# A change to a kernel

A Trainium2 kernel in Tile for eight cores. Each change is traced through the code before it is run; then its result is given, and at the end why.

## The inputs

From the reference program:

~~~python
kernel_name = 'mk_flamingo_gated_d2_seqx_r4_bf2016'
~~~

The reference program's inputs, by name, type and shape, before any split over the cores:

~~~text
x: bfloat16 [16, 256, 256]
ctx_1024: bfloat16 [16, 77, 256]
mask_BxSxS2_ff0: bfloat16 [16, 256, 77]
g_xattn: bfloat16 [2]
g_ffn: bfloat16 [2]
L0_xattn_w_q: bfloat16 [256, 256]
L0_xattn_b_q: bfloat16 [256]
L0_xattn_w_kv: bfloat16 [256, 512]
L0_xattn_b_kv: bfloat16 [512]
L0_xattn_w_out: bfloat16 [256, 256]
L0_xattn_b_out: bfloat16 [256]
L0_ffn_w1: bfloat16 [8, 256, 1024]
L0_ffn_b1: bfloat16 [8, 1024]
L0_ffn_w2: bfloat16 [8, 1024, 256]
L0_ffn_b2: bfloat16 [8, 256]
L0_ffn_wr: bfloat16 [256, 8]
L0_ffn_br: bfloat16 [8]
L1_xattn_wq_kernel: bfloat16 [256, 256]
L1_xattn_wq_bias: bfloat16 [256]
L1_xattn_wk_kernel: bfloat16 [256, 256]
L1_xattn_wk_bias: bfloat16 [256]
L1_xattn_wv_kernel: bfloat16 [256, 256]
L1_xattn_wv_bias: bfloat16 [256]
L1_ffn_Wg: bfloat16 [256, 8]
L1_ffn_bg: bfloat16 [8]
L1_ffn_W1: bfloat16 [8, 256, 256]
L1_ffn_b1: bfloat16 [8, 256]
L1_ffn_W2: bfloat16 [8, 256, 256]
L1_ffn_b2: bfloat16 [8, 256]
~~~

## The kernel

This version passes the check below. Parts that the changes do not touch are left out, as marked.

~~~python
import numpy as np
import concourse.bass as bass
import concourse.tile as tile
from concourse import mybir
from concourse.libnrt import PhysicalAddress, get_dma_mask_from_physical, logical_to_physical_core_id
F32 = mybir.dt.float32
BF = mybir.dt.bfloat16
F16 = mybir.dt.float16
I32 = mybir.dt.int32
U32 = mybir.dt.uint32
AF = mybir.ActivationFunctionType
OP = mybir.AluOpType
AX = mybir.AxisListType
ET = mybir.EngineType
ALL = ("core_a", "core_b", "hbm")
Z = 77
LNEXP = "natural_log_exp_and_others"
E = 8
def input_shard_spec():
    return {
        "x": (ALL, None, None),
        "ctx_1024": (ALL, None, None),
        "mask_BxSxS2_ff0": (ALL, None, None),
    }
def _bf(a):
    import ml_dtypes
    return np.ascontiguousarray(a).astype(ml_dtypes.bfloat16)
def _consts():
    p = np.arange(128)
    ident = np.eye(128)
# ... lines 31 to 37 left out
    big = -1e12
# ... lines 39 to 41 left out
    sgn = np.tile(np.where(np.arange(8) < 4, 1.0, -1.0)[None, :], (128, 1))
    top = np.zeros((128, 8))
    top[0, 4:] = -255
    parts = (("ident", ident), ("orow", np.tile(onerow, (1, 2))), ("m_sz", m_sz), ("_", np.zeros((128, 1))), ("m_zs", m_zs), ("ones", ones), ("tri", tri), ("sgn", sgn), ("top", top))
# ... lines 46 to 56 left out
    cf = np.zeros((128, 16), np.float32)
# ... lines 58 to 61 left out
    return _bf(cb), off, _bf(kr), cf, np.tile(np.arange(512, dtype=np.float16)[None, :], (128, 1)), _bf(hmx)
def kernel(tc, ins, outs, dbg=None):
# ... lines 64 to 71 left out
    with tc.sbuf_pool(name="cst", bufs=1) as cst, tc.sbuf_pool(name="wk", bufs=1) as wk, tc.psum_pool(name="ps", bufs=1) as ps:
        def big(shape=(128, 1024), dt=F32):
            return ps.tile(list(shape), dt, name="big", tag="big", bufs=2)
        def sm(shape=(128, 512), dt=F32):
            return ps.tile(list(shape), dt, name="sm", tag="sm", bufs=2)
        def acc(shape=(128, 512), dt=F32):
            return ps.tile(list(shape), dt, name="acc", tag="acc", bufs=2)
        RB1, RB2 = 0, 64
        rr = "(k p) f -> p k f"
        x = cst.tile([128, 4, 256], BF, name="x")
        nhalf = cst.tile([128, 2], F32, name="nhalf")
        eps = cst.tile([128, 1], F32, name="eps")
        rw = cst.tile([128, 4 * 288 + 3 * 256 + 16], BF, name="rw")
        wz = cst.tile([128, 128], BF, name="wz")
# ... lines 86 to 92 left out
        cb = cst.tile([128, cb_np.shape[1]], BF, name="cb")
        ctx = cst.tile([Z, 2, 256], BF, name="ctx")
# ... lines 95 to 97 left out
        wt = cst.tile([128, 2], F32, name="wt")
        wqp = [cst.tile([128, 2, 288], BF, name=f"wqp{i}") for i in range(2)]
        wkp = [cst.tile([128, 2, 288], BF, name=f"wkp{i}") for i in range(2)]
        wv = [cst.tile([128, 2, 256], BF, name=f"wv{i}") for i in range(2)]
        rows = cst.tile([128, 128], BF, name="rows")
# ... lines 103 to 109 left out
        nc.vector.memset(rw[:, 576:1936], 0.0)
        nc.vector.memset(rows[:], 0.0)
        nc.gpsimd.dma_start(out=wkp[0][:, :, 0:256], in_=ins["L0_xattn_w_kv"][:, 0:256].rearrange(rr, p=128))
        def brow(eng, ap, dst):
            eng.dma_start(out=dst[0:1, 0:256], in_=ap.unsqueeze(0))
        brow(nc.scalar, ins["L0_xattn_b_kv"][0:256], bqk[1])
        nc.scalar.dma_start(out=wqp[0][:, :, 0:256], in_=ins["L0_xattn_w_q"][:, :].rearrange(rr, p=128))
        nc.sync.dma_start(out=x[:, 2:4, :], in_=xv[:, 2:4, :])
        hmx = cst.tile([96, 6, 2 * Z], BF, name="hmx")
        nc.sync.dma_start(out=hmx[:], in_=d_hmx[:, :].rearrange("p (j z) -> p j z", j=6))
        nc.scalar.preload_act_table_set(LNEXP)
        brow(nc.sync, ins["L0_xattn_b_q"][:], bqk[0])
        nc.gpsimd.dma_start(out=wv[0][:], in_=ins["L0_xattn_w_kv"][:, 256:512].rearrange(rr, p=128))
        kbd = [cst.tile([112, 3, 6 if i == 0 else 3, 2, Z], BF, name=f"kbd{i}") for i in range(2)]
        nc.sync.dma_start(out=kbd[0][96:112], in_=d_kr[0])
        nc.sync.dma_start(out=cb[:, 384:], in_=d_cb[:, 384:])
        brow(nc.sync, ins["L0_xattn_b_kv"][256:512], bvb[0])
        msk = cst.tile([128, 4, Z], BF, name="msk")
        gg = cst.tile([128, 4], BF, name="gg")
        nc.sync.dma_start(out=gg[:, 0:2], in_=ins["g_xattn"][:].partition_broadcast(128))
        nc.sync.dma_start(out=gg[:, 2:4], in_=ins["g_ffn"][:].partition_broadcast(128))
        wout = cst.tile([128, 2, 256], BF, name="wout")
# ... lines 132 to 138 left out
        cf = cst.tile([128, 16], F32, name="cf")
        nc.sync.dma_start(out=cf[:], in_=d_cf[:, :])
        startup.__exit__(None, None, None)
        def c(name):
            o, w = cof[name]
            return cb[:, o:o + w]
        ident = c("ident")
        w1 = [cst.tile([128, 2, 1024], BF, name=f"w1_{e}", tag=f"wa{e}") for e in range(E)]
        w2 = [cst.tile([128, 8, 256], BF, name=f"w2_{e}") for e in range(E)]
        wrt = [cst.tile([128, 2, 8], BF, name=f"wrt{i}") for i in range(2)]
        io = cst.tile([128, 512], F16, name="io")
        v1 = cst.tile([128, E, 2, 256], BF, name="v1")
        v2 = cst.tile([128, E, 2, 256], BF, name="v2")
        bw = cst.tile([128, 2, 256], BF, name="bw")
        xs1 = [cst.tile([128, 2, 258], BF, name=f"xs1_{b}") for b in range(2)]
        oh1 = [cst.tile([128, 2, 258], BF, name=f"oh1_{b}") for b in range(2)]
        yE_all = cst.tile([128, 4, 2, 512], BF, name="yE")
        yE4 = [yE_all[:, e] for e in range(4)]
        yE = yE4 + yE4
        xE4 = [cst.tile([128, 2, 512], BF, name=f"xE{e}") for e in range(4)]
        xE = xE4 + xE4
        xs = cst.tile([128, 2, 1024], BF, name="xs")
        ys = cst.tile([128, 2, 1024], BF, name="ys")
        def late_loads():
            nc.sync.dma_start(out=rows[RB1:RB1 + 64, :], in_=ins["L0_ffn_b1"][:, :].rearrange("e (i c) -> (e i) c", c=128))
            nc.sync.dma_start(out=rows[RB2:RB2 + 16, :], in_=ins["L0_ffn_b2"][:, :].rearrange("e (i c) -> (e i) c", c=128))
            brow(nc.sync, ins["L1_xattn_wq_bias"][:], bqk[2])
            nc.sync.dma_start(out=wrt[0][:], in_=ins["L0_ffn_wr"][:, :].rearrange(rr, p=128))
            nc.sync.dma_start(out=brt[0][0:1, :], in_=ins["L0_ffn_br"][:].unsqueeze(0))
            nc.sync.dma_start(out=io[:], in_=d_io[:, :])
            nc.sync.dma_start(out=wqp[1][:, :, 0:256], in_=ins["L1_xattn_wq_kernel"][:, :].rearrange(rr, p=128))
            nc.sync.dma_start(out=kbd[1][96:112], in_=d_kr[1, :, :, 0:3])
            for e in range(E):
                nc.sync.dma_start(out=w1[e][:], in_=ins["L0_ffn_w1"][e].rearrange(rr, p=128))
                nc.sync.dma_start(out=w2[e][:], in_=ins["L0_ffn_w2"][e].rearrange(rr, p=128))
            nc.sync.dma_start(out=wrt[1][:], in_=ins["L1_ffn_Wg"][:, :].rearrange(rr, p=128))
            nc.sync.dma_start(out=brt[1][0:1, :], in_=ins["L1_ffn_bg"][:].unsqueeze(0))
            nc.sync.dma_start(out=bw[0:8, 1, :], in_=ins["L1_ffn_b2"][:, :])
            nc.sync.dma_start(out=v1[:], in_=ins["L1_ffn_W1"][:, :, :].rearrange("e (k p) f -> p e k f", p=128))
            nc.sync.dma_start(out=v2[:], in_=ins["L1_ffn_W2"][:, :, :].rearrange("e (k p) f -> p e k f", p=128))
        def late_fills(after):
            for buf, w in ((yE_all[:].rearrange("p e k n -> p (e k n)"), 4096), (xs[:, 0, 512:1024], 512), (xs[:, 1, 512:1024], 512), (bw[:, 0, :], 256)):
                n = w // 256
                v = buf.rearrange("p (n w) -> p n w", n=n)
                nc.gpsimd.tensor_copy(v[:, :, 0:1], after.unsqueeze(1).broadcast_to([128, n, 1]))
                for j in range(n):
                    nc.gpsimd.memset(v[:, j, :], 0.0)
            nc.sync.dma_start(out=bw[0:8, 0, :], in_=ins["L1_ffn_b1"][:, :])
            for b in range(2):
                nc.gpsimd.memset(xs1[b][:, :, 0:1], 0.0)
                nc.gpsimd.memset(xs1[b][:, :, 257:258], 0.0)
                nc.gpsimd.memset(oh1[b][:, 0, :], 0.0)
        tg = cst.tile([128, 4], F32, name="tg")
        nc.gpsimd.memset(kbd[1][0:96].rearrange("p g j b z -> p (g j b z)"), 0.0)
        bTb = cst.tile([128, 64], F32, name="bTb")
        def bias_cols2():
            pT = sm([128, 128])
            nc.tensor.matmul(pT[:, 0:96], lhsT=rows[:], rhs=ident[:, 0:96], start=True, stop=True)
            nc.vector.tensor_copy(bTb[:, 0:16], pT[:, 64:80])
            nc.vector.tensor_copy(bTb[:, 16:48].rearrange("p (a c) -> p a c", c=2), pT[:, 0:64].rearrange("p (a c) -> p a c", c=4)[:, :, 2:4])
        def warm(n, rhs, lhs=None, pool=None):
            pw = (pool or acc)()
            for _ in range(n):
                nc.tensor.matmul(pw[:, 0:rhs.shape[1]], lhsT=ident if lhs is None else lhs, rhs=rhs, start=True, stop=True, skip_group_check=True)
        def warm_table(fn, src):
            nc.scalar.activation(wt[0:src.shape[0], 0:1], src, fn)
        inv = float(1.0 / np.sqrt(32.0))
        ctxT = cst.tile([128, 2, 2, Z], BF, name="ctxT")
        warm(24, wz[:], wz[:])
        for b in range(2):
            p = sm([128, 2, 128], BF)
            for k in range(2):
                nc.tensor.transpose(p[:, k, 0:Z], ctx[:, b, k * 128:(k + 1) * 128], ident[0:Z, 0:Z])
            nc.scalar.activation(ctxT[:, :, b, :], p[:, :, 0:Z], AF.Identity)
        va = [cst.tile([Z, 2, 16 if i == 0 else 8, 17 if i == 0 else 33], BF, name=f"va{i}") for i in range(2)]
        def prep_k(i, pool, kts):
            d = 16 if i == 0 else 32
            hg = 96 // d
            for g in range(3):
                if i == 0 or g == 0:
                    pp = (sm if i == 0 and g == 2 else pool)()
                p = pp[:, 0:2 * Z] if i == 0 else pp[:, g * 2 * Z:(g + 1) * 2 * Z]
                for k in range(2):
                    nc.tensor.matmul(p[0:96, :], lhsT=wkp[i][:, k, g * 96:(g + 1) * 96], rhs=ctxT[:, k, :, :].rearrange("p b z -> p (b z)"), start=k == 0, stop=False)
                nc.tensor.matmul(p[0:96, :], lhsT=bqk[2 * i + 1][:, g * 96:(g + 1) * 96], rhs=c("orow")[:, 0:2 * Z], start=False, stop=True)
                nh = min(hg, 256 // d - g * hg)
                if i == 0:
                    kt = wk.tile([96, 2 * Z], BF, name="kt", bufs=3)
                    nc.scalar.activation(kt[:], p[0:96, :], AF.Identity)
                    kts.append((kt, nh))
                    yield
            if i == 1:
                for g in range(3):
                    for j in range(min(hg, 8 - g * hg)):
                        nc.scalar.activation(kbd[i][32 * j:32 * j + 32, g, j].rearrange("p b z -> p (b z)"), pp[32 * j:32 * j + 32, g * 2 * Z:(g + 1) * 2 * Z], AF.Identity)
                yield
        def split_k(eng, kts, g):
            kt, nh = kts[g]
            eng.tensor_tensor(
                out=kbd[0][0:96, g, 0:nh].rearrange("p j b z -> p j (b z)"),
                in0=kt[:].unsqueeze(1).broadcast_to([96, nh, 2 * Z]), in1=hmx[:, 0:nh, :], op=OP.mult)
        def prep_v(i, pool):
            d = 16 if i == 0 else 32
            nc.gpsimd.memset(va[i][:, :, :, d:d + 1], 1.0)
            p = pool()
            for b in range(2):
                o = p[0:Z, b * 256:(b + 1) * 256]
                for k in range(2):
                    nc.tensor.matmul(o, lhsT=ctxT[:, k, b, :], rhs=wv[i][:, k, :], start=k == 0, stop=False, skip_group_check=True)
                nc.tensor.matmul(o, lhsT=c("orow")[:, 0:Z], rhs=bvb[i], start=False, stop=True, skip_group_check=True)
            pv = p[0:Z, 0:512].rearrange("z (b h d) -> z b h d", b=2, d=d)
            if i == 0:
# ... lines 251 to 253 left out
        def ln_stats(xin, b, pool=False, order=(0, 1)):
            mv = wk.tile([128, 2, 2], F32, name="mv", bufs=3)
            sts = [wk.tile([128, 6], F32, name="st", bufs=4) for _ in range(2)]
            for t in order:
                nc.vector.bn_stats(sts[t][:], xin[:, 2 * b + t, :])
            for t in range(2):
                nc.vector.bn_aggr(mv[:, t, :], sts[t][:])
            rs = wk.tile([128, 2], F32, name="rs", bufs=3)
            ve = wk.tile([128, 2], F32, name="ve", bufs=3)
            if pool:
                nc.vector.tensor_scalar(ve[:].unsqueeze(2), mv[:, :, 1:2], 1e-5, None, OP.add)
                nc.gpsimd.tensor_tensor(rs[:], ve[:], nhalf[:], OP.pow)
            else:
                nc.scalar.activation(ve[:].unsqueeze(2), mv[:, :, 1:2], AF.Ln, bias=eps[:])
                nc.scalar.activation(rs[:], ve[:], AF.Exp, scale=-0.5)
            return mv, rs
        def ln_norm(xin, b, xn, o, mv, rs):
            for t in range(2):
                nc.vector.tensor_scalar(xn[:, o + t, :], xin[:, 2 * b + t, :], mv[:, t, 0:1], rs[:, t:t + 1], OP.subtract, OP.mult)
        def ln_out(xn, xnT, o, dve, pool=None):
            p = (pool or sm)([128, 2, 256], BF)
            for t in range(2):
                for k in range(2):
                    nc.tensor.transpose(p[:, k, t * 128:(t + 1) * 128], xn[:, o + t, k * 128:(k + 1) * 128], ident)
            if dve:
                nc.vector.tensor_copy(xnT[:, :, o * 128:o * 128 + 256], p[:])
            else:
                nc.scalar.activation(xnT[:, :, o * 128:o * 128 + 256], p[:], AF.Identity)
        lastp = {}
        def attention(i, xin, xout, b):
            H = 16 if i == 0 else 8
            d = 256 // H
            hg = 96 // d
            xn = wk.tile([128, 2, 256], BF, name="xa", bufs=2)
            xnT = wk.tile([128, 2, 256], BF, name="xaT", bufs=2)
            mv, rs = ln_stats(xin, b, i == 0)
            nm = wk.tile([128, 2, 112], BF, name="nm", bufs=2)
# ... lines 291 to 296 left out
            qa = wk.tile([112, 3, 256], BF, name="qa", bufs=2)
            swap = i == 1 and b == 1
            early = i == 1 and b == 0
            def query(g):
                p = acc() if (g < 2 if swap else g == 2) else sm()
                for k in range(2):
                    nc.tensor.matmul(p[0:96, 0:256], lhsT=wqp[i][:, k, g * 96:(g + 1) * 96], rhs=xnT[:, k, :], start=k == 0, stop=False)
                nc.tensor.matmul(p[0:96, 0:256], lhsT=bqk[2 * i][:, g * 96:(g + 1) * 96], rhs=c("orow"), start=False, stop=True)
                if (g == 2 if swap else early and g == 1):
                    nc.vector.tensor_scalar(qa[0:96, g, :], p[0:96, 0:256], inv, None, OP.mult)
                else:
                    nc.scalar.activation(qa[0:96, g, :], p[0:96, 0:256], AF.Identity, scale=1.0 if i == 0 else inv)
# ... lines 309 to 315 left out
            def scores(o, g, nh, tt):
                masked = i == 1 or tt == 0
                nc.tensor.matmul(o, lhsT=qa[0:96, g, tt * 128:(tt + 1) * 128], rhs=kbd[i][0:96, g, 0:nh, b, :], start=True, stop=not masked)
                if masked:
                    m = c("m_sz") if i == 0 else msk1[:, 2 * b + tt, :]
                    nc.tensor.matmul(o, lhsT=ident, rhs=m.unsqueeze(1).broadcast_to([128, nh, Z]), start=False, stop=True)
# ... lines 322 to 359 left out
            pt = wk.tile([Z, H, 256], BF, name="pt", tag="pt", bufs=2)
# ... lines 361 to 375 left out
            ao = wk.tile([128, 2, 256], BF, name="ao", bufs=2)
            pvs, rcs = [], {}
            def weigh(tt):
                p = acc()
                pv = p[:, 0:H * (d + 1)].rearrange("p (h e) -> p h e", e=d + 1)
                for h in range(H):
                    nc.tensor.matmul(pv[:, h, :], lhsT=pt[:, h, tt * 128:(tt + 1) * 128], rhs=va[i][:, b, h, :], start=True, stop=True, skip_group_check=True)
                pvs.append(pv)
            def scale(tt):
                pv, t = pvs[tt], 2 * b + tt
                if i == 0 or tt == 0:
                    for u in ((tt,) if i == 0 else (0, 1)):
                        rcs[u] = wk.tile([128, 16], F32, name="rc", bufs=4)
                        nc.vector.reciprocal(rcs[u][:, 0:H].unsqueeze(2), pvs[u][:, :, d:d + 1])
                rc = rcs[tt]
                if i == 0:
                    nc.vector.tensor_tensor(ao[:, tt, :].rearrange("p (h d) -> p h d", d=d), pv[:, :, 0:d], rc[:, 0:H].unsqueeze(2).broadcast_to([128, H, d]), OP.mult)
                else:
                    af = wk.tile([128, 256], F32, name="af", bufs=2)
                    nc.vector.tensor_tensor(af[:].rearrange("p (h d) -> p h d", d=d), pv[:, :, 0:d], rc[:, 0:H].unsqueeze(2).broadcast_to([128, H, d]), OP.mult)
                    (nc.vector if tt else nc.gpsimd).tensor_tensor(xout[:, t, :], af[:], xin[:, t, :], OP.add)
            weigh(0)
            yield "V0"
            if b == 0 and i == 0:
                scale(0)
                yield "W0"
# ... lines 402 to 408 left out
            if i == 0:
                pp = sm([128, 2, 2, 128], BF)
                for tt in range(2):
                    for k in range(2):
                        nc.tensor.transpose(pp[:, tt, k, :], ao[:, tt, k * 128:(k + 1) * 128], ident)
                aoT = wk.tile([128, 2, 2, 128], BF, name="aoT", bufs=2)
                nc.vector.tensor_copy(aoT[:], pp[:])
                po = sm([128, 2, 256])
                for tt in range(2):
                    nc.tensor.matmul(po[:, tt, :], lhsT=c("orow")[:, 0:128], rhs=bo, start=tt == 0, stop=False, skip_group_check=True)
                yield "P"
                for tt in range(2):
                    for k in range(2):
                        nc.tensor.matmul(po[:, tt, :], lhsT=aoT[:, tt, k, :], rhs=wout[:, k, :], start=False, stop=k == 1, skip_group_check=True)
                yield "G"
                sl = slice(2 * b, 2 * b + 2)
                nc.vector.scalar_tensor_tensor(out=xout[:, sl, :], in0=po[:], scalar=tg[:, 0:1], in1=xin[:, sl, :], op0=OP.mult, op1=OP.add)
            yield "F"
        def route(i, b, xnT, m8, ix, o):
            pl = sm([128, 2, 8])
            for t in range(2):
                u = o + t
                for k in range(2):
                    nc.tensor.matmul(pl[:, t, :], lhsT=xnT[:, k, u * 128:(u + 1) * 128], rhs=wrt[i][:, k, :], start=k == 0, stop=False)
                nc.tensor.matmul(pl[:, t, :], lhsT=c("orow")[:, 0:128], rhs=brt[i], start=False, stop=True)
            for t in range(2):
                nc.vector.max(m8[:, 2 * b + t, :], pl[:, t, :])
                nc.vector.max_index(ix[:, 2 * b + t, :], m8[:, 2 * b + t, :], pl[:, t, :])
        def moe1(xin, xout, b):
            xn = wk.tile([128, 2, 256], BF, name="xa", bufs=2)
            xnT = wk.tile([128, 2, 256], BF, name="xaT", bufs=2)
            m8 = wk.tile([128, 4, 8], F32, name="m8", bufs=2)
            ix = wk.tile([128, 4, 8], U32, name="ix", bufs=2)
            sel = wk.tile([128, 2, 24], BF, name="sel1", bufs=2)
            slot = wk.tile([128, 2], F32, name="slot1", bufs=2)
            late = cst.tile([128, 8, 256], BF, name=f"late{b}", tag=f"wa{4 + b}")
            perm, permT, ys1, ysT = (late[:, 2 * j:2 * j + 2, :] for j in range(4))
            ohS, ohT = oh1[b][:, 0, :], oh1[b][0:8, 1, 1:257]
            h = wk.tile([128, 2, 258], BF, name="h1", bufs=2)
            xs = xs1[b]
            sl = slice(2 * b, 2 * b + 2)
            v = {}
            def stats():
                v["mv"], v["rs"] = ln_stats(xin, b, True, (1, 0))
            def norm():
                ln_norm(xin, b, xn, 0, v["mv"], v["rs"])
            def trans():
                ln_out(xn, xnT, 0, b == 1)
            def routes():
                route(1, b, xnT, m8, ix, 0)
            def places():
                iob = cf[:, 0:8].unsqueeze(1).broadcast_to([128, 2, 8])
                ixb = ix[:, sl, 0:1].broadcast_to([128, 2, 8])
                nc.vector.tensor_tensor(sel[:, :, 8:16], iob, ixb, OP.is_equal)
                nc.vector.tensor_tensor(sel[:, :, 0:4], iob[:, :, 0:4], ixb[:, :, 0:4], OP.is_gt)
                nc.vector.tensor_tensor(sel[:, :, 4:8], ixb[:, :, 4:8], iob[:, :, 4:8], OP.is_gt)
                nc.vector.tensor_tensor(sel[:, :, 16:24], sel[:, :, 8:16], c("sgn").unsqueeze(1).broadcast_to([128, 2, 8]), OP.mult)
                pc = sm([128, 8])
                for t in range(2):
                    for j in range(2):
                        nc.tensor.matmul(pc[:], lhsT=c("ones"), rhs=sel[:, t, 8 * j:8 * j + 8], start=t + j == 0, stop=t + j == 2)
                cnt = wk.tile([128, 8], I32, name="cnt1", bufs=2)
                nc.vector.tensor_scalar(cnt[:], pc[:], 1.0, None, OP.add)
                pr = sm([128, 2, 8])
                for t in range(2):
                    nc.tensor.matmul(pr[:], lhsT=c("ones"), rhs=sel[:, t, 0:8].unsqueeze(1).broadcast_to([128, 2, 8]), start=t == 0, stop=False, skip_group_check=True)
                nc.tensor.matmul(pr[:, 1, :], lhsT=c("ones"), rhs=sel[:, 0, 8:16], start=False, stop=False, skip_group_check=True)
                nc.tensor.matmul(pr[:], lhsT=c("orow")[:, 0:128], rhs=c("top").unsqueeze(1).broadcast_to([128, 2, 8]), start=False, stop=False, skip_group_check=True)
                nc.tensor.matmul(pr[:], lhsT=c("tri"), rhs=sel[:, :, 8:16], start=False, stop=True, skip_group_check=True)
                v["cnt"], v["pr"] = cnt, pr
            def slots():
                pos = wk.tile([128, 2, 8], F32, name="pos1", bufs=2)
                nc.vector.tensor_tensor(pos[:], v["pr"][:], sel[:, :, 16:24], OP.mult)
                nc.vector.tensor_reduce(slot[:], pos[:], AX.X, OP.add)
            def perms():
                for t in range(2):
                    nc.vector.tensor_scalar(perm[:, t, :], io[:, 0:256], slot[:, t:t + 1], None, OP.is_equal)
                sl16 = wk.tile([128, 2], BF, name="sl1", bufs=2)
                nc.gpsimd.tensor_copy(sl16[:], slot[:])
                v["sl"] = sl16
            def loads():
                _, cv = nc.values_load_multi_w_load_instructions(v["cnt"][0:1, 0:8], engines=(ET.PE,), min_val=1, max_val=257, skip_runtime_bounds_check_because="prefix counts over 256 tokens, plus 1")
                one = (1, 1)
                for e in range(0, E, 4):
                    nc.tensor.move_shape([nc.tensor.shape_register(8 * b + e + j) for j in range(4)], [[(1 if e == 0 else -1, cv[e + j]), one, one, one] for j in range(4)])
            def sort():
                for k in range(2):
                    p = acc([128, 256])
                    for t in range(2):
                        nc.tensor.matmul(p[:], lhsT=xn[:, t, k * 128:(k + 1) * 128], rhs=perm[:, t, :], start=t == 0, stop=t == 1)
                    if k:
                        nc.scalar.activation(xs[:, 1, 1:257], p[:], AF.Identity)
                    else:
                        nc.vector.tensor_copy(xs[:, 0, 1:257], p[:])
                p = big([128, 2, 256])
                for t in range(2):
                    nc.tensor.matmul(p[0:8, 0, :], lhsT=sel[:, t, 8:16], rhs=perm[:, t, :], start=t == 0, stop=t == 1, skip_group_check=True)
                for t in range(2):
                    nc.tensor.matmul(p[0:8, 1, t * 128:(t + 1) * 128], lhsT=sel[:, t, 8:16], rhs=ident, start=True, stop=True, skip_group_check=True)
                nc.scalar.activation(oh1[b][0:8, :, 1:257], p[0:8], AF.Identity)
            def lists():
                p = sm([128, 2, 128])
                for t in range(2):
                    nc.tensor.matmul(p[:, t, :], lhsT=v["sl"][:, t:t + 1].broadcast_to([128, 128]), rhs=ident, start=True, stop=True, skip_group_check=True)
                slb = wk.tile([128, 256], F16, name="slb1", bufs=2)
                nc.scalar.activation(slb[:], p[:].rearrange("p t s -> p (t s)"), AF.Identity)
                for q in range(2):
                    nc.gpsimd.tensor_scalar(permT[:, q, :], slb[:], cf[:, 8 + q:9 + q], None, OP.is_equal)
            def experts(o, w, cols, src, bias):
                for e in (3, 2, 1, 0, 4, 5, 6, 7):
                    sp = nc.tensor.shape_register(8 * b + e)
                    turn = (lambda a: a) if e < 4 else (lambda a: a[:, ::-1])
                    for k in range(2):
                        nc.tensor.matmul(turn(o[:, 0:258]).shape_from_register(sp), lhsT=w[:, e, k, cols], rhs=turn(src[:, k, :]).shape_from_register(sp), start=k == 0, stop=k == 1 and not bias, skip_group_check=True)
                    if bias:
                        nc.tensor.matmul(turn(o[:, 0:258]).shape_from_register(sp), lhsT=bw[:, 0, cols], rhs=turn(ohS).shape_from_register(sp), start=False, stop=True, skip_group_check=True)
            def up(it):
                ph = big()
                experts(ph, v1, slice(it * 128, it * 128 + 128), xs, True)
                nc.scalar.activation(h[:, it, :], ph[:, 0:258], AF.Gelu)
            def down(f):
                py = acc()
                experts(py, v2, slice(f * 128, f * 128 + 128), h, False)
                nc.scalar.activation(ys1[:, f, :], py[:, 1:257], AF.Identity)
            def turned():
                p = sm([128, 2, 2, 128], BF)
                for f in range(2):
                    for q in range(2):
                        nc.tensor.transpose(p[:, q, f, :], ys1[:, f, q * 128:(q + 1) * 128], ident)
                nc.vector.tensor_copy(ysT, p[:].rearrange("p q f c -> p q (f c)"))
            def finish(t):
                y = sm([128, 256])
                for q in range(2):
                    nc.tensor.matmul(y[:], lhsT=permT[:, q, t * 128:(t + 1) * 128], rhs=ysT[:, q, :], start=q == 0, stop=False)
                nc.tensor.matmul(y[:], lhsT=ohT[:, t * 128:(t + 1) * 128], rhs=bw[0:8, 1, :], start=False, stop=True)
                nc.vector.scalar_tensor_tensor(out=xout[2 * b + t][:], in0=y[:], scalar=tg[:, 3:4], in1=xin[:, 2 * b + t, :], op0=OP.mult, op1=OP.add)
            st = {"S": stats, "N": norm, "T": trans, "R": routes, "A": places, "B": slots, "P": perms, "L": loads, "X": sort, "I": lists, "V": turned}
            for q in range(2):
                st[f"U{q}"] = lambda q=q: up(q)
                st[f"D{q}"] = lambda q=q: down(q)
                st[f"Y{q}"] = lambda q=q: finish(q)
            return st
        def moe0_in(xin, b, st):
            if b == 0:
                st["xn"] = wk.tile([128, 4, 256], BF, name="xn", bufs=1)
                st["xnT"] = wk.tile([128, 2, 512], BF, name="xnT", bufs=2)
                st["m8"] = wk.tile([128, 4, 8], F32, name="m8", bufs=2)
                st["ix"] = wk.tile([128, 4, 8], U32, name="ix", bufs=2)
            mv, rs = ln_stats(xin, b)
            st["rs"] = rs[:, 0:1]
            yield "S"
            ln_norm(xin, b, st["xn"], 2 * b, mv, rs)
            yield "N"
            ln_out(st["xn"], st["xnT"], 2 * b, b == 1)
            yield "T"
            route(0, b, st["xnT"], st["m8"], st["ix"], 2 * b)
            yield "R"
        def moe0(xin, xout, stt):
            nit = 8
            xn, m8, ix = stt["xn"], stt["m8"], stt["ix"]
            sel = wk.tile([128, 4, 16], BF, name="sel", bufs=2)
            iob = cf[:, 0:8].unsqueeze(1).broadcast_to([128, 4, 8])
            ixb = ix[:, :, 0:1].broadcast_to([128, 4, 8])
            nc.vector.tensor_tensor(sel[:, :, 0:8], iob, ixb, OP.is_gt)
            nc.vector.tensor_tensor(sel[:, :, 8:16], iob, ixb, OP.is_equal)
            gs = wk.tile([128, 4], F32, name="gs", bufs=2)
            gd = wk.tile([128, 4], F32, name="gd")
            nc.vector.tensor_tensor(gd[:].unsqueeze(2), m8[:, :, 1:2], m8[:, :, 0:1], OP.subtract)
            nc.scalar.activation(gd[:], gd[:], AF.Exp)
            warm_table(AF.Gelu, gd[:, 0:1])
            pc = sm([128, 512])
            for t in range(4):
                nc.tensor.matmul(pc[:, 0:16], lhsT=c("ones"), rhs=sel[:, t, :], start=t == 0, stop=t == 3)
            cnt = wk.tile([128, 16], I32, name="cnt", bufs=2)
# ... lines 583 to 590 left out
            pos = wk.tile([128, 4, 8], F32, name="pos", bufs=2)
            nc.vector.tensor_tensor(pos[:], pr[:], sel[:, :, 8:16], OP.mult)
            slot = wk.tile([128, 4], F32, name="slot", bufs=2)
            nc.vector.tensor_reduce(slot[:], pos[:], AX.X, OP.add)
            sl16 = wk.tile([128, 4], F16, name="sl16", bufs=2)
            nc.vector.tensor_copy(sl16[:], slot[:])
            perm = wk.tile([128, 4, 512], BF, name="perm", tag="perm", bufs=1)
# ... lines 598 to 606 left out
            gi = wk.tile([128, 4], F32, name="gi")
# ... lines 608 to 613 left out
            def window(e):
                eng = nc.vector if e < 4 else nc.gpsimd
                eng.tensor_copy(xE[e][:], xs[:, :, bass.ds(ov[e], 512)])
# ... lines 617 to 622 left out
            for e in range(0, E, 4):
                nc.vector.move_shape([nc.vector.shape_register(e + j) for j in range(4)], [[(1, cv[e + j]), one, one, one] for j in range(4)])
            def up(e, hT):
                sp, sz = nc.tensor.shape_register(2 * e), nc.tensor.shape_register(2 * e + 1)
                sa, sa2 = nc.scalar.shape_register(2 * e), nc.scalar.shape_register(2 * e + 1)
                def mm(o, it, start):
                    for k in range(2):
                        nc.tensor.matmul(o.shape_from_register(sp), lhsT=w1[e][:, k, it * 128:(it + 1) * 128], rhs=(xE[e][:, k, :] if e else xs[:, k, 0:512]).shape_from_register(sp), start=start and k == 0, stop=k == 1)
                for i4 in range(0, nit, 4):
                    pb = big((128, 2, 512))
                    for j in range(2):
                        r = RB1 + e * nit + i4 + j
                        nc.tensor.matmul(pb[:, j, :].shape_from_register(sp), lhsT=rows[:], rhs=ident[:, r:r + 1].broadcast_to([128, 512]).shape_from_register(sz), start=True, stop=False)
                        mm(pb[:, j, :], i4 + j, False)
                    nc.scalar.activation(hT[:, i4:i4 + 2, :].shape_from_register(sa2), pb[:].shape_from_register(sa2), AF.Gelu)
                    yield
                    for j in (2, 3):
                        p1 = sm()
                        mm(p1[:], i4 + j, True)
                        nc.scalar.activation(hT[:, i4 + j, :].shape_from_register(sa), p1[:].shape_from_register(sa), AF.Gelu, bias=bTb[:, 14 + e * 4 + i4 // 2 + j:15 + e * 4 + i4 // 2 + j])
                        yield
            def down(e, hT):
                sp, sv = nc.tensor.shape_register(2 * e), nc.vector.shape_register(e)
                for f in range(2):
                    py = acc()
                    for it in range(nit):
                        nc.tensor.matmul(py[:].shape_from_register(sp), lhsT=w2[e][:, it, f * 128:(f + 1) * 128], rhs=hT[:, it, :].shape_from_register(sp), start=it == 0, stop=it == nit - 1)
                        if it == nit // 2 - 1:
                            yield
                    nc.vector.tensor_scalar((yE[e][:, f, :] if e else ys[:, f, 0:512]).shape_from_register(sv), py[:].shape_from_register(sv), bTb[:, e * 2 + f:e * 2 + f + 1], None, OP.add)
                    yield
                if e:
                    nc.vector.tensor_copy(ys[:, :, bass.ds(ov[e], 512)], yE[e])
                yield
            hTs = [wk.tile([128, nit, 512], BF, name="hT", tag="pt", bufs=2)]
# ... lines 658 to 664 left out
            slb = wk.tile([128, 512], F16, name="slb", bufs=1)
            nc.vector.tensor_copy(slb[:], p[:])
            permT = wk.tile([128, 4, 512], BF, name="permT", bufs=1)
            for q in range(4):
                nc.vector.tensor_scalar(permT[:, q, :], slb[:], cf[:, 8 + q:9 + q], None, OP.is_equal)
            for e in range(E):
                dn = down(e, hTs[e])
                if e + 1 < E:
                    if e + 4 < E:
                        window(e + 4)
                    hTs.append(wk.tile([128, nit, 512], BF, name="hT", tag="pt", bufs=2))
# ... lines 676 to 682 left out
            ysT = wk.tile([128, 4, 256], BF, name="ysT", tag="perm", bufs=1)
# ... lines 684 to 705 left out
        def steps(*gens):
            for g in gens:
                next(g, None)
        def run(gens, text):
            for w in text.split():
                g = gens[int(w[0])]
                got = g[w[1:]]() or w[1:] if isinstance(g, dict) else next(g)
                assert got == w[1:], (w, got)
        x1 = cst.tile([128, 4, 256], F32, name="x1", tag="xr", bufs=2)
        msk1 = cst.tile([128, 4, Z], BF, name="msk1")
        mskT = cst.tile([Z, 2, 256], BF, name="mskT")
        def prep_m():
            nc.gpsimd.tensor_scalar(msk1[:], msk[:], -1e9, None, OP.mult)
            p = big([128, 2, 256], BF)
            for b in range(2):
                for t in range(2):
                    nc.tensor.transpose(p[0:Z, b, t * 128:(t + 1) * 128], msk1[:, 2 * b + t, :], ident)
            nc.scalar.activation(mskT[:], p[0:Z], AF.Identity)
        ag = (attention(0, x, x1, 0), attention(0, x, x1, 1))
        with tc.manual_schedule(engines={ET.DVE, ET.Activation, ET.PE, ET.Pool}):
            run(ag, "0S 0N")
            warm(5, wz[:], wz[:])
            kts = []
            k0 = prep_k(0, acc, kts)
            steps(k0, k0)
            warm(3, wz[:], wz[:])
            run(ag, "0T")
            steps(k0)
            warm(4, wz[:], wz[:])
            split_k(nc.vector, kts, 0)
            run(ag, "1S")
            split_k(nc.gpsimd, kts, 2)
            run(ag, "0q0 0q1 0Q")
            split_k(nc.vector, kts, 1)
            run(ag, "1N")
            run(ag, "0C 1T 0D 1q0 1q1 1Q 0M 1C1 0E1 1C2 0E2 1C3 1C4 0E3 1C5 1D 1M")
            prep_v(0, sm)
            nc.scalar.activation(tg[:], gg[:], AF.Exp, scale=2.0)
            nc.vector.tensor_scalar(tg[:], tg[:], 1.0, None, OP.add)
            nc.vector.reciprocal(tg[:], tg[:])
            nc.vector.tensor_scalar(tg[:], tg[:], -2.0, 1.0, OP.mult, OP.add)
            run(ag, "0E4 1E1 1E2 0V0 0W0 1E3 0V1 0W1 1E4")
            late_loads()
            st0 = {}
            ag += (moe0_in(x1, 0, st0), moe0_in(x1, 1, st0))
            run(ag, "0P 0G 0F 1V0 1V1 1W0 1W1 2S 1P 1G 2N 1F 2T 3S 2R")
            for _ in prep_k(1, big, None):
                pass
            prep_v(1, big)
            run(ag, "3N 3T")
            prep_m()
            warm(3, ident)
            bias_cols2()
            run(ag, "3R")
            warm(10, ident)
            x2 = cst.tile([128, 4, 256], F32, name="x2", tag="xr", bufs=2)
            g0 = moe0(x1, x2, st0)
            next(g0)
        late_fills(st0["rs"])
        if dbg is not None:
            nc.gpsimd.dma_start(out=dbg["x1"][:, :, :].rearrange("t p f -> p t f"), in_=x1[:])
        next(g0)
        x3 = cst.tile([128, 4, 256], F32, name="x3", tag="xr", bufs=2)
        mine = [cst.tile([128, 256], BF, name=f"mine{t}") for t in range(4)]
        every = [cst.tile([128, 7, 256], BF, name=f"every{t}", tag=f"wa{t}") for t in range(4)]
        with tc.collective(replica_groups=[list(range(8))], shared_outs=[v[:] for v in every], sems=4) as cc:
            with tc.manual_schedule(engines={ET.DVE, ET.Activation, ET.PE, ET.Pool}):
                ag = (attention(1, x2, x3, 0), attention(1, x2, x3, 1), moe1(x3, mine, 0), moe1(x3, mine, 1))
                wide = c("orow")
                next(g0)
                run(ag, "0S")
                next(g0)
                wide = c("orow")
                run(ag, "0N 0T 0q0 1S 0q1 1N 0C 0Q 1T 0D 1q0 0M 1q1 1C1 0E1 0E2 1C2 1Q 1C3 1C4 1C5 1D 0V0 0V1 1M")
                warm(6, wide, pool=big)
                run(ag, "0W0 0W1 1E1 2S 1E2 2N 2T 1V0 1V1 1W0 1W1")
                warm_table(AF.Gelu, lastp[1][0:Z, 7, 255:256])
                run(ag, "3S 2R")
                warm(10, wide, pool=big)
                run(ag, "2A 3N 2B 3T 2L 2P 3R 2X 3A 2U0 3B 3P 3X 3L 2U1 2D0 3U0 2D1 3U1 2I 3I 3D0 3D1 2V 2Y0 2Y1 3V 3Y0 3Y1")
            if dbg is not None:
                nc.gpsimd.dma_start(out=dbg["x2"][:, :, :].rearrange("t p f -> p t f"), in_=x2[:])
                nc.gpsimd.dma_start(out=dbg["x3"][:, :, :].rearrange("t p f -> p t f"), in_=x3[:])
            for arm in tc.SwitchCoreId([ET.Pool, ET.SP]):
                par = arm.node_id_4
                first = arm.logical - arm.logical % 8
                phys = [logical_to_physical_core_id(first % 128 + r, par, trn_type="TRN2") for r in range(8)]
                rank = arm.logical % 8
                if rank:
                    pa = PhysicalAddress.from_phys(phys[0], node_id=par)
                    for t in range(4):
                        cc.remote_dma(every[t][:, rank - 1, :], mine[t][:], remote_sem=cc.sems[t], pid=pa.pnc, routing_id=pa.rid, dma_engine_mask=get_dma_mask_from_physical(phys[rank], phys[0]))
                else:
                    cc.wait_entry_barrier(synchronizes=[v[:] for v in every])
                    inc = sum(bin(get_dma_mask_from_physical(phys[r], phys[0])).count("1") for r in range(1, 8))
                    ov = out[:, :, :].rearrange("(r b) (t p) f -> p r b t f", r=8, p=128)
                    for t in range(4):
                        if t == 2:
                            for u in range(2):
                                cc.wait_inc(cc.sems[u], inc, acquire=[every[u][:]])
                                nc.sync.dma_start(out=ov[:, 1:8, u // 2, u % 2, :], in_=every[u][:])
                        nc.sync.dma_start(out=ov[:, 0, t // 2, t % 2, :], in_=mine[t][:])
                    for t in range(2, 4):
                        cc.wait_inc(cc.sems[t], inc, acquire=[every[t][:]])
                        nc.sync.dma_start(out=ov[:, 1:8, t // 2, t % 2, :], in_=every[t][:])
~~~

## The check

Each version is built for the chip and then run in the instruction-level simulator with its race detector on. The run must end, and the outputs must be finite and agree with the reference within bounds. A version can fail by a data race, a semaphore race, a deadlock, NaN or inf, wrong values, a read of memory that it has not written, or a refusal by the build. The simulator fills memory that was never written with NaN and refuses most reads of bytes that still belong to an earlier tile. Tile gives a tile its slot at its first write; tiles of one tag take their slots in the order in which the code first writes them, while other ready work may be reordered; a deadlock over slots is found when the kernel is built.

## Change 1, to the kernel above

~~~diff
--- before.py
+++ after.py
@@ -150,8 +150,8 @@
         v1 = cst.tile([128, E, 2, 256], BF, name="v1")
         v2 = cst.tile([128, E, 2, 256], BF, name="v2")
         bw = cst.tile([128, 2, 256], BF, name="bw")
-        xs1 = [cst.tile([128, 2, 258], BF, name=f"xs1_{b}") for b in range(2)]
-        oh1 = [cst.tile([128, 2, 258], BF, name=f"oh1_{b}") for b in range(2)]
+        xs1 = cst.tile([128, 2, 258], BF, name="xs1")
+        oh1 = cst.tile([128, 2, 258], BF, name="oh1")
         yE_all = cst.tile([128, 4, 2, 512], BF, name="yE")
         yE4 = [yE_all[:, e] for e in range(4)]
         yE = yE4 + yE4
@@ -161,6 +161,7 @@
         ys = cst.tile([128, 2, 1024], BF, name="ys")
         def late_loads():
             nc.sync.dma_start(out=rows[RB1:RB1 + 64, :], in_=ins["L0_ffn_b1"][:, :].rearrange("e (i c) -> (e i) c", c=128))
+            nc.sync.dma_start(out=rows[80:96, :], in_=ins["L1_ffn_b1"][:, :].rearrange("e (i c) -> (e i) c", c=128))
             nc.sync.dma_start(out=rows[RB2:RB2 + 16, :], in_=ins["L0_ffn_b2"][:, :].rearrange("e (i c) -> (e i) c", c=128))
             brow(nc.sync, ins["L1_xattn_wq_bias"][:], bqk[2])
             nc.sync.dma_start(out=wrt[0][:], in_=ins["L0_ffn_wr"][:, :].rearrange(rr, p=128))
@@ -184,10 +185,9 @@
                 for j in range(n):
                     nc.gpsimd.memset(v[:, j, :], 0.0)
             nc.sync.dma_start(out=bw[0:8, 0, :], in_=ins["L1_ffn_b1"][:, :])
-            for b in range(2):
-                nc.gpsimd.memset(xs1[b][:, :, 0:1], 0.0)
-                nc.gpsimd.memset(xs1[b][:, :, 257:258], 0.0)
-                nc.gpsimd.memset(oh1[b][:, 0, :], 0.0)
+            nc.gpsimd.memset(xs1[:, :, 0:1], 0.0)
+            nc.gpsimd.memset(xs1[:, :, 257:258], 0.0)
+            nc.gpsimd.memset(oh1[:, 0, :], 0.0)
         tg = cst.tile([128, 4], F32, name="tg")
         nc.gpsimd.memset(kbd[1][0:96].rearrange("p g j b z -> p (g j b z)"), 0.0)
         bTb = cst.tile([128, 64], F32, name="bTb")
@@ -195,6 +195,7 @@
             pT = sm([128, 128])
             nc.tensor.matmul(pT[:, 0:96], lhsT=rows[:], rhs=ident[:, 0:96], start=True, stop=True)
             nc.vector.tensor_copy(bTb[:, 0:16], pT[:, 64:80])
+            nc.vector.tensor_copy(bTb[:, 48:64], pT[:, 80:96])
             nc.vector.tensor_copy(bTb[:, 16:48].rearrange("p (a c) -> p a c", c=2), pT[:, 0:64].rearrange("p (a c) -> p a c", c=4)[:, :, 2:4])
         def warm(n, rhs, lhs=None, pool=None):
             pw = (pool or acc)()
@@ -434,6 +435,78 @@
             for t in range(2):
                 nc.vector.max(m8[:, 2 * b + t, :], pl[:, t, :])
                 nc.vector.max_index(ix[:, 2 * b + t, :], m8[:, 2 * b + t, :], pl[:, t, :])
+        def moe1_dense(xin, xout, b):
+            xn = wk.tile([128, 2, 256], BF, name="xa", bufs=2)
+            xnT = wk.tile([128, 2, 256], BF, name="xaT", bufs=2)
+            mk = cst.tile([128, E, 256], BF, name="mk", tag="wa4")
+            selT = wk.tile([8, 256], BF, name="selT")
+            ixr = wk.tile([128, 256], BF, name="ixr", bufs=2)
+            ixf = wk.tile([128, 2], BF, name="ixf", bufs=2)
+            sl = slice(2 * b, 2 * b + 2)
+            v = {}
+            def stats():
+                v["mv"], v["rs"] = ln_stats(xin, b, True, (1, 0))
+            def norm():
+                ln_norm(xin, b, xn, 0, v["mv"], v["rs"])
+            def trans():
+                ln_out(xn, xnT, 0, b == 1)
+            def routes():
+                m8 = wk.tile([128, 4, 8], F32, name="m8", bufs=2)
+                ix = wk.tile([128, 4, 8], U32, name="ix", bufs=2)
+                route(1, b, xnT, m8, ix, 0)
+                nc.vector.tensor_copy(ixf[:].unsqueeze(2), ix[:, sl, 0:1])
+            def spread():
+                p = sm([128, 2, 128])
+                for t in range(2):
+                    nc.tensor.matmul(p[:, t, :], lhsT=ixf[:, t:t + 1].broadcast_to([128, 128]), rhs=ident, start=True, stop=True, skip_group_check=True)
+                nc.vector.tensor_copy(ixr[:], p[:].rearrange("p t s -> p (t s)"))
+            def onehot():
+                nc.vector.tensor_scalar(selT[:], ixr[0:8, :], cf[0:8, 8:9], None, OP.is_equal)
+            def up(e2):
+                if e2 == 0:
+                    v["hE"] = wk.tile([128, E, 2, 256], BF, name="hE", tag="pt", bufs=2)
+                hE = v["hE"]
+                ph = big((128, 2, 2, 256))
+                for j in range(2):
+                    e = 2 * e2 + j
+                    for it in range(2):
+                        for k in range(2):
+                            nc.tensor.matmul(ph[:, j, it, :], lhsT=v1[:, e, k, it * 128:(it + 1) * 128], rhs=xnT[:, k, :], start=k == 0, stop=k == 1, skip_group_check=True)
+                for j in range(2):
+                    e = 2 * e2 + j
+                    for it in range(2):
+                        nc.scalar.activation(hE[:, e, it, :], ph[:, j, it, :], AF.Gelu, bias=bTb[:, 48 + 2 * e + it:49 + 2 * e + it])
+            def gate(e):
+                hE = v["hE"]
+                nc.vector.tensor_scalar(mk[:, e, :], ixr[:], float(e), None, OP.is_equal)
+                nc.vector.tensor_tensor(hE[:, e], hE[:, e], mk[:, e, :].unsqueeze(1).broadcast_to([128, 2, 256]), OP.mult)
+            def down(e2, t):
+                if e2 == 0:
+                    v["y", t] = acc([128, 256])
+                y = v["y", t]
+                last = e2 == E // 2 - 1
+                if last:
+                    nc.tensor.matmul(y[:], lhsT=selT[:, t * 128:(t + 1) * 128], rhs=bw[0:8, 1, :], start=False, stop=False, skip_group_check=True)
+                for e in (2 * e2, 2 * e2 + 1):
+                    for it in range(2):
+                        nc.tensor.matmul(y[:], lhsT=v["hE"][:, e, it, t * 128:(t + 1) * 128], rhs=v2[:, e, it, :], start=e == 0 and it == 0, stop=last and e % 2 == 1 and it == 1, skip_group_check=True)
+            def downs(e2):
+                down(e2, 0)
+                if e2:
+                    down(e2 - 1, 1)
+                if e2 == E // 2 - 1:
+                    down(e2, 1)
+            def finish(t):
+                nc.vector.scalar_tensor_tensor(out=xout[2 * b + t][:], in0=v["y", t][:], scalar=tg[:, 3:4], in1=xin[:, 2 * b + t, :], op0=OP.mult, op1=OP.add)
+            st = {"S": stats, "N": norm, "T": trans, "R": routes, "K": spread, "O": onehot}
+            for q in range(E // 2):
+                st[f"U{q}"] = lambda q=q: up(q)
+                st[f"G{2 * q}"] = lambda q=q: gate(2 * q)
+                st[f"G{2 * q + 1}"] = lambda q=q: gate(2 * q + 1)
+                st[f"D{q}"] = lambda q=q: downs(q)
+            for t in range(2):
+                st[f"Y{t}"] = lambda t=t: finish(t)
+            return st
         def moe1(xin, xout, b):
             xn = wk.tile([128, 2, 256], BF, name="xa", bufs=2)
             xnT = wk.tile([128, 2, 256], BF, name="xaT", bufs=2)
@@ -443,9 +516,9 @@
             slot = wk.tile([128, 2], F32, name="slot1", bufs=2)
             late = cst.tile([128, 8, 256], BF, name=f"late{b}", tag=f"wa{4 + b}")
             perm, permT, ys1, ysT = (late[:, 2 * j:2 * j + 2, :] for j in range(4))
-            ohS, ohT = oh1[b][:, 0, :], oh1[b][0:8, 1, 1:257]
+            ohS, ohT = oh1[:, 0, :], oh1[0:8, 1, 1:257]
             h = wk.tile([128, 2, 258], BF, name="h1", bufs=2)
-            xs = xs1[b]
+            xs = xs1
             sl = slice(2 * b, 2 * b + 2)
             v = {}
             def stats():
@@ -493,7 +566,7 @@
                     nc.tensor.move_shape([nc.tensor.shape_register(8 * b + e + j) for j in range(4)], [[(1 if e == 0 else -1, cv[e + j]), one, one, one] for j in range(4)])
             def sort():
                 for k in range(2):
-                    p = acc([128, 256])
+                    p = sm([128, 256])
                     for t in range(2):
                         nc.tensor.matmul(p[:], lhsT=xn[:, t, k * 128:(k + 1) * 128], rhs=perm[:, t, :], start=t == 0, stop=t == 1)
                     if k:
@@ -505,7 +578,7 @@
                     nc.tensor.matmul(p[0:8, 0, :], lhsT=sel[:, t, 8:16], rhs=perm[:, t, :], start=t == 0, stop=t == 1, skip_group_check=True)
                 for t in range(2):
                     nc.tensor.matmul(p[0:8, 1, t * 128:(t + 1) * 128], lhsT=sel[:, t, 8:16], rhs=ident, start=True, stop=True, skip_group_check=True)
-                nc.scalar.activation(oh1[b][0:8, :, 1:257], p[0:8], AF.Identity)
+                nc.scalar.activation(oh1[0:8, :, 1:257], p[0:8], AF.Identity)
             def lists():
                 p = sm([128, 2, 128])
                 for t in range(2):
@@ -527,7 +600,7 @@
                 experts(ph, v1, slice(it * 128, it * 128 + 128), xs, True)
                 nc.scalar.activation(h[:, it, :], ph[:, 0:258], AF.Gelu)
             def down(f):
-                py = acc()
+                py = sm()
                 experts(py, v2, slice(f * 128, f * 128 + 128), h, False)
                 nc.scalar.activation(ys1[:, f, :], py[:, 1:257], AF.Identity)
             def turned():
@@ -770,7 +843,7 @@
         every = [cst.tile([128, 7, 256], BF, name=f"every{t}", tag=f"wa{t}") for t in range(4)]
         with tc.collective(replica_groups=[list(range(8))], shared_outs=[v[:] for v in every], sems=4) as cc:
             with tc.manual_schedule(engines={ET.DVE, ET.Activation, ET.PE, ET.Pool}):
-                ag = (attention(1, x2, x3, 0), attention(1, x2, x3, 1), moe1(x3, mine, 0), moe1(x3, mine, 1))
+                ag = (attention(1, x2, x3, 0), attention(1, x2, x3, 1), moe1_dense(x3, mine, 0), moe1(x3, mine, 1))
                 wide = c("orow")
                 next(g0)
                 run(ag, "0S")
@@ -780,9 +853,7 @@
                 warm(6, wide, pool=big)
                 run(ag, "0W0 0W1 1E1 2S 1E2 2N 2T 1V0 1V1 1W0 1W1")
                 warm_table(AF.Gelu, lastp[1][0:Z, 7, 255:256])
-                run(ag, "3S 2R")
-                warm(10, wide, pool=big)
-                run(ag, "2A 3N 2B 3T 2L 2P 3R 2X 3A 2U0 3B 3P 3X 3L 2U1 2D0 3U0 2D1 3U1 2I 3I 3D0 3D1 2V 2Y0 2Y1 3V 3Y0 3Y1")
+                run(ag, "2U0 3S 2R 2U1 2K 2U2 3N 2O 2G0 3T 2G1 2U3 3R 2D0 3A 2G2 3L 3B 3P 2G3 2D1 3X 2G4 2G5 2D2 3I 3U0 2G6 2G7 3U1 2D3 3D0 3D1 2Y0 2Y1 3V 3Y0 3Y1")
             if dbg is not None:
                 nc.gpsimd.dma_start(out=dbg["x2"][:, :, :].rearrange("t p f -> p t f"), in_=x2[:])
                 nc.gpsimd.dma_start(out=dbg["x3"][:, :, :].rearrange("t p f -> p t f"), in_=x3[:])
~~~

### Trace

1. The hunks in order:
   - (a) `xs1` and `oh1` become single cst tiles instead of one per half.
   - (b) `late_loads` adds a sync DMA of `L1_ffn_b1` into `rows[80:96, :]`.
   - (c) The `late_fills` memsets address the single tiles.
   - (d) `bias_cols2` adds `bTb[:, 48:64]` from `pT[:, 80:96]`.
   - (e) `moe1_dense` is new: tiles mk (tag wa4), selT, ixr, ixf, hE (tag pt); PSUM tags sm, big, acc.
   - (f) `moe1` reads the single `xs1`/`oh1`; `sort` and `down` move from acc to sm.
   - (g) `ag[2]` becomes the dense form for half 0, and the last schedule string is rewritten without `warm(10)`.

2. Hunks a, c. Does half 0 still need its own `xs1` or `oh1`? Only `moe1(x3, mine, 1)` touches them now. Columns 0 and 257 of `xs1` and all of `oh1[:, 0, :]` are zeroed in `late_fills`. Columns 1 to 256 are written by `sort`, as is `oh1[0:8, 1, 1:257]`, which is `ohT`. Every byte read has a writer.

3. Hunk b. RB1 takes rows 0 to 63, RB2 rows 64 to 79, so 80 to 95 are free in the printed uses. `[8,256]` under "e (i c) -> (e i) c" with c=128 gives 16 rows of 128, with row 80+2e+i holding `b1[e, 128i:128i+128]`. The DMA follows the memset of `rows` and precedes `bias_cols2`; Tile orders both by tile access. moe0 selects columns `r = RB1 + e*nit + i4 + j`, at most 0+56+4+1=61, so the new rows meet zeros of the identity.

4. Hunk d. The matmul uses `ident[:, 0:96]`, so `pT[p, 80+2e+it] = b1[e, 128it+p]`. The old `bTb` users reach at most 14+28+2+3=47, so 48 to 63 is free. The dense bias is `bTb[:, 48+2e+it:49+2e+it]`: e=0,it=0 is 48, e=7,it=1 is 63. An fp32 [128,1] scalar suits the activation.

5. Routing in the dense form. `route` writes `m8` and `ix` rows 0 and 1, and `ixf` copies `ix[:, sl, 0:1]`, values 0 to 7, exact in bf16. In `spread`, `lhsT=ixf[:, t:t+1].broadcast_to([128, 128])` against `ident` gives out[m, n] = ixf[n], so every partition of `ixr` holds the 256 expert ids. `onehot` compares `ixr[0:8, :]` with `cf[0:8, 8:9]`. The fill of `cf` is left out; `lists` uses the same column to turn slot numbers into a permutation with `io`-based `perm`, which requires column 8 to be the partition number. selT row e then marks the tokens of expert e.

6. `up`. `big((128, 2, 2, 256))` is 4096 B, two banks, the size of the tag. `ph[:, j]` fills one bank with two groups. Does the second start destroy the first? By the Trainium skill's PSUM page a first matmul clears bits over the bank, not data. Group it=0 has finished its k=0 and k=1 before it=1 starts, so its values stay. Four `up` calls need four big tiles on two slots: U2 waits for the activations of U0, which wait on nothing later.

7. hE is 8·2·256·2 = 8192 B, equal to hT under tag pt. It is the next tile after the two attention(1) tiles. `0V1`, `1V1` and the `warm_table` read of `lastp[1]` are all issued before `2U0`, so a slot can be freed. mk is 4096 B, equal to `w1[4]` under wa4, whose readers end in moe0; the old `late0` no longer competes for that tag.

8. Order of gates and downs. G0 and G1 precede D0; G2, G3 precede D1; G4, G5 precede D2; G6, G7 precede D3. `downs(0)` runs half t=0 of pair 0; `downs(1)` pair 1 for t=0 and pair 0 for t=1; `downs(2)` pair 2 and pair 1; `downs(3)` pair 3, then pairs 2 and 3 for t=1. Each pair is visited once per t, always after gating. `ixr` is written first, since K precedes G0, and each gate writes `mk[:, e, :]` before it multiplies. `hE[:, e]` multiplies in place with both inputs starting at partition 0, so the quadrant hang does not arise.

9. Accumulation into y. start holds only for `e == 0 and it == 0`; the selT matmul in the last pair has start=False. Could it meet a clear bit? The opening matmul sets all 256 columns on 128 partitions, and no other start falls in that bank while y lives. y0 and y1 are separate acc tiles and thus separate banks. The final stop is e=7, it=1. K=8 for selT with `bw[0:8, 1, :]`, both at partition 0.

10. Does acc run out? y0 and y1 hold both slots from D0 and D1 until Y0 and Y1. In that span the step string has 3A (sm), 3X (sm and big), 3I (sm), 3U (big) and 3D (sm after hunk f). None takes acc, and the attention reads end with `1W1`. This is the reason hunk f closes the cycle that acc in `sort` would have made.

11. Does sm run out instead? `3A` takes pc and pr; pr lives until `3B`. Between them stand only `2G2` and `3L`, neither with an sm tile, and pc is drained by cnt. `3X` takes two sm tiles, drained by DVE and ACT. 3I, 3D0, 3D1, 3V, 3Y0, 3Y1 each take one, with its reader issued in the same step. DVE reads for Y0 of half 0 wait only on D3, issued earlier. No engine waits on a later entry of its own queue.

12. The sparse half's order: 3S 3N 3T 3R 3A 3L 3B 3P 3X 3I 3U 3D 3V 3Y. `3L` needs cnt from 3A; shape registers 8 to 15 are set before `3U0`. Moving L before B changes nothing it reads. `py = sm()` still holds 258 columns in one bank, and the experts' prefixes and suffixes cover columns 1 to 256 as in acc.

13. Slots of m8, ix: m8 and ix of the dense half are now called in `routes`; the two halves' tiles are first written at 2R, then 3R; two slots follow moe0's dead tile. Space: selT 512, ixr 2·512 and small ixf against 2064 B removed; no growth.

14. Values. `ph` follows W1ᵀ·xnᵀ with the tile indices that `experts` uses; `y[token, :]` sums gated h against `v2[:, e, it, :]`, plus b2. Ungated experts are finite, so times 0 gives 0. `finish` applies `tg[:, 3:4]` and the residual as in the sparse form.

15. Forecast: no fault found. The riskiest new access is the long-lived pair of y tiles in acc, closed by `p = sm([128, 256])` and `py = sm()` in moe1. What remains open is the left-out fill of `cf` and parts of `attention`. The version should pass.

Verdict before the run: it passes the check (chance of passing: 90 in 100).

### Result

The version passed the check.

## Why change 1 passed

A near version deadlocked:

~~~text
concourse.bass_interp.DeadlockException: Deadlock detected!
Tile acc_1911 (needed by I-1912, InstMatmult from kernel.py::571) is waiting for a slot of tag 'acc' (without tag= or offset=, a tile's tag is its name) of pool 'ps' (bufs=2); all of that tag's slots are held by acc_1844, acc_1906.
If the tiles on a line above must be live at the same time, raise bufs= for their tag or give some of them another tag.
Core 0, ins I-1913, InstMatmult from kernel.py::571 deadlocked waiting for instruction I-1912, InstMatmult from kernel.py::571 to start in instruction I-1913
[cut]
~~~

From that version to this one:

~~~diff
--- before.py
+++ after.py
@@ -567,5 +567,5 @@
             def sort():
                 for k in range(2):
-                    p = acc([128, 256])
+                    p = sm([128, 256])
                     for t in range(2):
                         nc.tensor.matmul(p[:], lhsT=xn[:, t, k * 128:(k + 1) * 128], rhs=perm[:, t, :], start=t == 0, stop=t == 1)
@@ -601,5 +601,5 @@
                 nc.scalar.activation(h[:, it, :], ph[:, 0:258], AF.Gelu)
             def down(f):
-                py = acc()
+                py = sm()
                 experts(py, v2, slice(f * 128, f * 128 + 128), h, False)
                 nc.scalar.activation(ys1[:, f, :], py[:, 1:257], AF.Identity)
~~~

The tightest place is tag `acc`, which has `bufs=2`. `v["y", t] = acc([128, 256])` opens one y tile in `2D0` and the other in `2D1`. Both stay live until the DVE reads them in `2Y0` and `2Y1`, after `2D3` has written the last pairs. The schedule puts `3X` between `2D1` and `2D2`, so any `acc` tile in `sort` would need a third slot.

The near version had exactly that: `p = acc([128, 256])` in `sort`. Its message says `acc_1911`, needed by I-1912, waits while `acc_1844` and `acc_1906` hold both slots. The holders are the two y tiles, the last two `acc` tiles that the schedule opens before `3X`; `down(0, 1)` issues four matmuls, which fits between `acc_1906` and `acc_1911`. The PE work is in a manual schedule, so `2D2` and `2D3` stand behind the stuck matmul, and the reads that free the slots need them. That is the cycle.

`p = sm([128, 256])` breaks it: each of the two `sm` tiles in `sort` is drained by a copy issued in the same step. The rule is from the code and the message: a tile waiting for a slot must not precede, on its in-order queue, the work that frees the slot.

`py = sm()` keeps `3D0` off `acc` too. With only that line on `acc`, the printed order suggests a stall rather than a cycle, since `2Y0` does not depend on `3D0`; not run.

The trace in hindsight. The forecast was right, and by the real cause. Step 10 decided it: y0 and y1 hold both `acc` slots from D0 and D1 until Y0 and Y1, and no step of the other half in that span takes `acc`. It named the cycle that `acc` in `sort` would make before the message showed it. The recount agrees: 8192 B for `hE`, 47 as the last old `bTb` column, 2064 B removed. Step 5 inferred column 8 of `cf` from `lists`, because its fill is left out, and step 10 took the end of the attention's `acc` reads from partly printed code. The pass settles both open doubts of step 15 for the simulator's inputs; it settles nothing about the chip.

To carry over. When a change lets PSUM accumulators live across interleaved steps of another half, count the slots of their tag over that span in the schedule string, and check that no step issued on the PE before the closing matmuls takes a further tile of that tag.
